# A change to a kernel

A Trainium2 kernel in raw Bass. Each change is traced through the code before it is run; then its result is given, and at the end why.

## The inputs

From the reference program:

~~~python
kernel_name = 'mk_decoder_preln_d1_seqx_r8_ec0aa5'
~~~

The reference program's inputs, by name, type and shape:

~~~text
x: float32 [2, 256, 256]
ctx_2048: float32 [2, 512, 256]
mask_BxS2_bk0: bool [2, 512]
L0_attn_Wq: float32 [256, 256]
L0_attn_bq: float32 [256]
L0_attn_Wk: float32 [256, 256]
L0_attn_bk: float32 [256]
L0_attn_Wv: float32 [256, 256]
L0_attn_bv: float32 [256]
L0_attn_Wo: float32 [256, 256]
L0_attn_bo: float32 [256]
L0_ffn_router_weight: float32 [16, 256]
L0_ffn_router_bias: float32 [16]
L0_ffn_gate_up_proj: float32 [16, 256, 512]
L0_ffn_gate_up_proj_bias: float32 [16, 512]
L0_ffn_down_proj: float32 [16, 256, 256]
L0_ffn_down_proj_bias: float32 [16, 256]
~~~

## The kernel

This version passes the check below. Parts that the changes do not touch are left out, as marked.

~~~python
import math
from contextlib import ExitStack
import concourse.bass as bass
from concourse import mybir
F32 = mybir.dt.float32
F32R = mybir.dt.float32r
BF16 = mybir.dt.bfloat16
U8 = mybir.dt.uint8
ALU = mybir.AluOpType
ACT = mybir.ActivationFunctionType
AX = mybir.AxisListType
P = 128
B, S, D = 2, 256, 256
M = 512
H, DH = 16, 16
E, F = 16, 256
TOP_K = 4
T = B * S
NC = T // P
QC = S // P
KD = D // P
KM = M // P
HG = 4
NG = H // HG
G8 = P // DH
BLK = 3
HP = 32
EPS = 1e-5
ALPHA, LIMIT = 1.702, 7.0
GLU_MAX = LIMIT / (1.0 + math.exp(-ALPHA * LIMIT))
NEG = -1e30
HUGE = 3e38
GU = 2 * F * KD
DW = D * KD
def decoder_layer(nc, x_d, ctx_d, ctxT_d, wqkv_d, wo_d, params_d, rows_d, mask_d, dbias_d, we_d, out_d):
    ctx = ExitStack()
    with ctx:
        def sb(name, shape, dt=F32):
            return ctx.enter_context(nc.sbuf_tensor(name, shape, dt))
        def sem(name):
            return ctx.enter_context(nc.semaphore(name))
        PS = ctx.enter_context(nc.psum_tensor("PS", [P, 8, 512], F32))
        first_use = ExitStack()
        x = first_use.enter_context(nc.sbuf_tensor("x", [P, NC, D], F32))
        ctxT = first_use.enter_context(nc.sbuf_tensor("ctxT", [P, B * KD, M], F32))
        wqkv = first_use.enter_context(nc.sbuf_tensor("wqkv", [P, 3, KD, D], F32))
        first_use.close()
        keys_high0 = sb("keys_high0", [P, KD, M], F32R)
        keys_low = sb("keys_low", [P, B * KD, M], F32R)
        keys_high1 = sb("keys_high1", [P, KD, M], F32R)
        rest_of_wqkv = sb("rest_of_wqkv", [P, KD, D])
        ctx_sb = sb("ctx_sb", [P, B * KM, D])
        wo = sb("wo", [P, KD, D])
        params = sb("params", [P, 4 + 4 * E + KD * E])
        rows = sb("rows", [P, 2 * D + E])
        mask8 = sb("mask8", [P, B * M], U8)
        dbias = sb("dbias", [E, D])
        raw_g = [sb(f"raw_g{i}", [P, GU]) for i in range(2)]
        raw_w = [sb(f"raw_w{i}", [P, DW]) for i in range(2)]
        bq, bk = params[:, 0:2], params[:, 2:4]
        gub = params[:, 4:4 + 4 * E].rearrange("p (e g m) -> p e g m", e=E, g=2)
        routerT = params[:, 4 + 4 * E:].rearrange("p (k e) -> p k e", k=KD)
        bv_b, bo_b, rb_b = rows[:, 0:D], rows[:, D:2 * D], rows[:, 2 * D:]
        ident = sb("ident", [P, P])
        causal = sb("causal", [P, BLK * P])
        headmask = sb("headmask", [P, G8])
# ... lines 67 to 110 left out
        sel_eq = sb("sel_eq", [P, NC, E])
        sel = sb("sel", [P, NC, E])
        dlog = sb("dlog", [P, NC, E])
        elog = sb("elog", [P, NC, E])
        root = sb("root", [P, NC, E])
        esel = sb("esel", [P, NC, E])
        etot = sb("etot", [P, NC])
        erec = sb("erec", [P, NC])
        score = sb("score", [P, NC, E])
        scoreT = sb("scoreT", [E, T])
        XH = sb("XH", [P, KD, T], F32R)
        XL = sb("XL", [P, KD, T], F32R)
        WHg = [sb(f"WHg{i}", [P, KD, 2, F], F32R) for i in range(2)]
        WLg = [sb(f"WLg{i}", [P, KD, 2, F], F32R) for i in range(2)]
        WHd = [sb(f"WHd{i}", [P, KD, D], F32R) for i in range(2)]
        WLd = [sb(f"WLd{i}", [P, KD, D], F32R) for i in range(2)]
        HH = [sb(f"HH{i}", [P, KD, T], F32R) for i in range(2)]
        HL = [sb(f"HL{i}", [P, KD, T], F32R) for i in range(2)]
        bup1 = sb("bup1", [P, E, 2])
# ... lines 130 to 141 left out
        param_in, row_in, ctx_in, ctxT_in, wo_in, mask_in, dbias_in = (
            sem(n) for n in ("param_in", "row_in", "ctx_in", "ctxT_in", "wo_in", "mask_in", "dbias_in"))
# ... lines 144 to 147 left out
        bn_done, stat_done, rstd_done, xn_done = sem("bn_done"), sem("stat_done"), sem("rstd_done"), sem("xn_done")
# ... lines 149 to 164 left out
        xpt_done, xav_done, x3_done = sem("xpt_done"), sem("xav_done"), sem("x3_done")
        xh_done, xl_done = sem("xh_done"), sem("xl_done")
        kh_done, kl_done, qh_done, ql_done = (sem(n) for n in ("kh_done", "kl_done", "qh_done", "ql_done"))
        logit_ps, dlog_done, elog_done, score_done = sem("logit_ps"), sem("dlog_done"), sem("elog_done"), sem("score_done")
        scoreT_ps, scoreT_done, dbias_ps = sem("scoreT_ps"), sem("scoreT_done"), sem("dbias_ps")
        whg_done, wlg_done, whd_done, wld_done = sem("whg_done"), sem("wlg_done"), sem("whd_done"), sem("wld_done")
        gu_done, glu_done, up_done, upc_done = (sem(n) for n in ("gu_done", "glu_done", "up_done", "upc_done"))
        hid_done, hh_done, hl_done, y_done, acc_done = (
            sem(n) for n in ("hid_done", "hh_done", "hl_done", "y_done", "acc_done"))
        out_done = sem("out_done")
        XS_BANK, XT_BANK, XV_BANK = (7, 2, 4, 5), (3, 4, 6, 3), (1, 2, 4, 5)
        NV = 2 * B * NG
        Q_BANK = (2, 7)
        TAIL = 2 * NG + 3
        block = ctx.enter_context(nc.Block())
        def wait(eng, s, value):
            if not isinstance(value, int) or value > 0:
                eng.wait_ge(s, value)
        LAST = E - 1
        LAST_BANK = (6, 6, 7, 0)
        PARTS = [(b, m) for b in range(B) for m in range(KD)]
        def all_experts(eng, body, last):
            for e in (0, 1):
                body(e, e, 0)
            with eng.Fori(1, E // 2 - 1) as pair:
                for slot in (0, 1):
                    body(pair * 2 + slot, slot, pair)
            body(LAST - 1, 0, LAST // 2)
            last()
# ... lines 194 to 196 left out
        def _(sp):
            for c in (0, 2):
                sp.dma_start(x[:, c, :], xv[:, c, :]).then_inc(x_in[c], 16)
            for j in (1, 0, 2):
                sp.dma_start(wqkv[:, j], wqkv_d[:, j]).then_inc(qkv_in[j], 16)
            sp.dma_start(rows[:, :], rows_d.rearrange("(a n) -> a n", a=1).to_broadcast([P, 2 * D + E])).then_inc(row_in, 16)
            for e in range(2):
                sp.dma_start(raw_g[e][:, :], we_d[e, :, 0:GU]).then_inc(raw_g_in[e], 16)
                sp.dma_start(raw_w[e][:, :], we_d[e, :, GU:]).then_inc(raw_w_in[e], 16)
            sp.dma_start(wo[:, :, :], wo_d).then_inc(wo_in, 16)
            sp.dma_start(mask8[:, :], mask_d.rearrange("(a n) -> a n", a=1).to_broadcast([P, B * M])).then_inc(mask_in, 16)
            sp.dma_start(ctxT[:, :, :], ctxT_d).then_inc(ctxT_in, 16)
            sp.dma_start(ctx_sb[:, :, :], ctx_d.rearrange("b (c p) d -> p (b c) d", p=P)).then_inc(ctx_in, 16)
            sp.dma_start(dbias[:, :], dbias_d).then_inc(dbias_in, 16)
            with sp.Fori(1, E // 2) as pair:
                for slot in (0, 1):
                    sp.wait_ge(wlg_done, pair * 2 + slot - 1)
                    expert = we_d[bass.ts(pair * 2 + slot, 1)].rearrange("e p n -> p (e n)")
                    sp.dma_start(raw_g[slot][:, :], expert[:, 0:GU]).then_inc(raw_g_in[slot], 16)
                    sp.wait_ge(wld_done, pair * 2 + slot - 1)
                    sp.dma_start(raw_w[slot][:, :], expert[:, GU:]).then_inc(raw_w_in[slot], 16)
            for c in range(NC):
                sp.wait_ge(acc_done, NC * E + c + 1)
                sp.dma_start(ov[:, c, :], acc[:, c, :]).then_inc(out_done, 16)
            sp.wait_ge(out_done, 16 * NC)
        @block.gpsimd
        def _(pool):
            step = [0]
            def link(ins):
                step[0] += 1
                ins.then_inc(const_step, 1)
                pool.wait_ge(const_step, step[0])
            g = nc.gpsimd
            g.memset(warm[:, :], 0.0).then_inc(warm_done, 1)
# ... lines 231 to 233 left out
            g.affine_select(out=ident[:, :], in_=ident[:, :], compare_op=ALU.not_equal, fill=1.0, base=0,
                            pattern=[[-1, P]], channel_multiplier=1).then_inc(ident_done, 1)
            link(g.memset(headmask[:, :], -DH ** -0.25))
            link(g.affine_select(out=headmask[:, :], in_=headmask[:, :], compare_op=ALU.is_ge, fill=0.0, base=0,
                                 pattern=[[-DH, G8]], channel_multiplier=1))
            g.affine_select(out=headmask[:, :], in_=headmask[:, :], compare_op=ALU.is_ge, fill=0.0, base=DH - 1,
                            pattern=[[DH, G8]], channel_multiplier=-1).then_inc(mask_done, 1)
            link(g.memset(causal[:, :], 0.0))
            for cols in (slice(0, P), slice(2 * P, BLK * P)):
                g.affine_select(out=causal[:, cols], in_=causal[:, cols], compare_op=ALU.is_ge, fill=-NEG, base=0,
                                pattern=[[-1, P]], channel_multiplier=1).then_inc(causal_done, 1)
            g.memset(ones_f[:, :], 1.0)
            g.memset(vp[:, :, :, DH:HP], 1.0)
            def rstds(n):
                chunks = slice((n - 1) % B * QC, (n - 1) % B * QC + QC)
                pool.wait_ge(stat_done, n + 1)
                g.tensor_tensor(rstd[:, chunks], ve[:, chunks], half[:, chunks], ALU.pow).then_inc(rstd_done, 1)
            pool.wait_ge(row_in, 16)
            for c in range(NC):
                pool.wait_ge(x_in[c], 16)
                i = g.tensor_tensor(xb[:, c, :], x[:, c, :], bo_b, ALU.add)
            i.then_inc(xb_done, 1)
            def low_gate_up(e, slot):
                wait(pool, whg_done, e + 1)
                wait(pool, gu_done, (e - 1) * 4)
                g.tensor_tensor(WLg[slot][:, :, :, :].rearrange("p k g f -> p (k g f)"), raw_g[slot][:, :],
                                WHg[slot][:, :, :, :].rearrange("p k g f -> p (k g f)").bitcast(F32), ALU.subtract
                                ).then_inc(wlg_done, 1)
            def low_down(e, slot):
                wait(pool, whd_done, e + 1)
                wait(pool, y_done, (e - 1) * 2)
                g.tensor_tensor(WLd[slot][:, :, :].rearrange("p k d -> p (k d)"), raw_w[slot][:, :],
                                WHd[slot][:, :, :].rearrange("p k d -> p (k d)").bitcast(F32), ALU.subtract
                                ).then_inc(wld_done, 1)
            def low_keys(m):
                pool.wait_ge(kh_done, m + 1)
                g.tensor_tensor(kl[m], kT[:, m, :], kh[m].bitcast(F32), ALU.subtract).then_inc(kl_done, 1)
            def masks():
                def linked(ins):
                    step[0] += 1
                    ins.then_inc(const_step, 1)
                    pool.wait_ge(const_step, step[0])
                pool.wait_ge(mask_in, 16)
                linked(g.tensor_copy(pen[:, :], mask8[:, :]))
                pool.wait_ge(valid_done, B)
                for b in range(B):
                    g.tensor_scalar(pen[:, b * M:(b + 1) * M], pen[:, b * M:(b + 1) * M], valid[:, b:b + 1], -NEG,
                                    ALU.subtract, ALU.mult).then_inc(pen_done, 1)
            def split_router():
                pool.wait_ge(param_in, 16)
                g.tensor_copy(rth, routerT).then_inc(router_high, 1)
                pool.wait_ge(router_high, 1)
                g.tensor_tensor(rtl, routerT, rth.bitcast(F32), ALU.subtract).then_inc(router_low, 1)
            def split_keys(b):
                pool.wait_ge(ctxT_in, 16)
                if b == 1:
                    pool.wait_ge(v_ps, NC)
                raw = ctxT[:, b * KD:(b + 1) * KD, :]
                g.tensor_copy(cth[b], raw).then_inc(cth_done, 1)
                pool.wait_ge(cth_done, b + 1)
                g.tensor_tensor(ctl[b], raw, cth[b].bitcast(F32), ALU.subtract).then_inc(ctl_done, 1)
            def high_gate_up(e):
                pool.wait_ge(raw_g_in[e], 16)
                g.tensor_copy(WHg[e][:, :, :, :].rearrange("p k g f -> p (k g f)"), raw_g[e][:, :]).then_inc(whg_done, 1)
            def high_down(e):
                pool.wait_ge(raw_w_in[e], 16)
                g.tensor_copy(WHd[e][:, :, :].rearrange("p k d -> p (k d)"), raw_w[e][:, :]).then_inc(whd_done, 1)
            low_keys(0)
            low_keys(1)
            high_gate_up(0)
            low_gate_up(0, 0)
            high_down(0)
            low_down(0, 0)
            high_gate_up(1)
            low_gate_up(1, 1)
            split_router()
            split_keys(0)
            masks()
            split_keys(1)
            for n in range(1, 5):
                rstds(n)
            def expert(e, slot, pair):
                if not isinstance(e, int) or e + 2 < E:
                    low_gate_up(e + 2, slot)
                if not isinstance(e, int) or e + 1 < LAST:
                    low_down(e + 1, 1 - slot)
            def last():
                pass
            all_experts(pool, expert, last)
        @block.scalar
        def _(act):
            a = nc.scalar
# ... lines 326 to 336 left out
            def high_gate_up(e, slot, pair):
                act.wait_ge(raw_g_in[slot], pair * 16 + 16)
                wait(act, gu_done, (e - 1) * 4)
                a.activation(WHg[slot][:, :, :, :].rearrange("p k g f -> p (k g f)"), raw_g[slot][:, :], ACT.Copy
                             ).then_inc(whg_done, 1)
            def high_down(e, slot, pair):
                act.wait_ge(raw_w_in[slot], pair * 16 + 16)
                wait(act, y_done, (e - 1) * 2)
                a.activation(WHd[slot][:, :, :].rearrange("p k d -> p (k d)"), raw_w[slot][:, :], ACT.Copy
                             ).then_inc(whd_done, 1)
            def high_keys(m):
                act.wait_ge(k_done, m + 1)
                a.activation(kh[m], kT[:, m, :], ACT.Copy).then_inc(kh_done, 1)
            def high_queries(m):
                act.wait_ge(q_done, m + 1)
                for r in range(2):
                    i = a.activation(qh[m][:, r], q2[m][:, r], ACT.Copy)
                i.then_inc(qh_done, 1)
# ... lines 355 to 357 left out
            def exps(v):
                for j in range(2):
                    act.wait_ge(max_done, 2 * v + j + 1)
                    if v >= 2:
                        act.wait_ge(pT_done, 2 * v + j - 3)
                    for qc, cols in ((0, slice(0, P)), (1, slice(P, BLK * P))):
                        i = a.activation(pr[:, v % 2, j, cols], masked[:, v % 2, j, cols], ACT.Exp,
                                         bias=nmax[:, v % 2, j, qc:qc + 1], scale=-1.0)
                    i.then_inc(exp_done, 1)
            def context_exp(c):
                act.wait_ge(xbias_done, c + 1)
                a.activation(xp[c % 2], xp[c % 2], ACT.Exp, bias=xbias[:, c:c + 1], scale=xscale[:, c:c + 1],
                             accum_out=xsum[:, c:c + 1]).then_inc(xexp_done, 1)
            def context_take(c):
                act.wait_ge(xpT_done, c + 1)
                if c >= 2:
                    act.wait_ge(xav_done, c - 1)
                a.activation(xpt[c % 2].rearrange("p h q -> p (h q)"), PS[:, XT_BANK[c], :], ACT.Copy
                             ).then_inc(xpt_done, 1)
            def turned(bank, tokens):
                n = tokens.stop - tokens.start
                return PS[:, bank, 0:KD * n].rearrange("p (k n) -> p k n", k=KD)
            def high_tokens(bank, n, tokens, done):
                act.wait_ge(lnT_done, n)
                a.activation(XH[:, :, tokens], turned(bank, tokens), ACT.Copy).then_inc(done, 1)
            for v in range(NV + 2):
# ... lines 384 to 408 left out
                if v == TAIL:
                    act.wait_ge(lnT_done, 3)
                    a.activation(attT[:, :, 0:S], turned(7, slice(0, S)), ACT.Copy).then_inc(attT_done[0], 1)
                if v == NV:
                    context_exp(0)
            context_take(0)
            context_exp(1)
            def take_chunk(dst, c, bank, n, done):
                act.wait_ge(lnT_done, n)
                a.activation(dst[:, :, c * P:(c + 1) * P], PS[:, bank, 0:KD * P].rearrange("p (k n) -> p k n", k=KD), ACT.Copy
                             ).then_inc(done, 1)
            take_chunk(attT, 2, 7, 5, attT_done[1])
            take_chunk(attT, 3, 0, 6, attT_done[1])
            context_take(1)
            high_tokens(7, 7, slice(S, S + P), yh_done)
            high_tokens(3, 8, slice(S + P, T), yh_done)
            context_exp(2)
            context_exp(3)
            act.wait_ge(xs_done, 2)
            context_take(2)
            context_take(3)
            high_tokens(0, 9, slice(0, S), xh_done)
            a.preload_act_table_set("gelu_apprx_sigmoid_and_others")
            act.wait_ge(xs_done, NC)
            high_tokens(6, 10, slice(S, S + P), xh_done)
            high_tokens(4, 11, slice(S + P, T), xh_done)
            act.wait_ge(dlog_done, 1)
            a.activation(elog[:, :, :], dlog[:, :, :], ACT.Tanh, scale=0.125).then_inc(elog_done, 1)
            def expert(e, slot, pair):
                def take(m):
                    act.wait_ge(gu_done, e * 4 + (2 * m + 1))
                    wait(act, hid_done, e * 2 + (m - 1))
                    a.activation(glu[:, m, :], PS[:, 2 * m, :], ACT.Gelu_apprx_sigmoid, bias=gub[:, bass.ds(e, 1), 0, m]
                                 ).then_inc(glu_done, 1)
                    act.wait_ge(gu_done, e * 4 + (2 * m + 2))
                    a.activation(upc[:, m, :], PS[:, 2 * m + 1, :], ACT.Identity, bias=bup1[:, bass.ds(e, 1), m]
                                 ).then_inc(up_done, 1)
                def high(m):
                    act.wait_ge(hid_done, e * 2 + (m + 1))
                    wait(act, y_done, (e - 1) * 2)
                    a.activation(HH[slot][:, m, :], hid[:, m, :], ACT.Copy).then_inc(hh_done, 1)
                take(0)
                take(1)
                high(0)
                high(1)
                if not isinstance(e, int) or e + 2 < E:
                    high_gate_up(e + 2, slot, pair + 1)
                if not isinstance(e, int) or e + 1 < LAST:
                    high_down(e + 1, 1 - slot, pair + slot)
            def last():
                def take(b, m):
                    half_ = slice(b * S, (b + 1) * S)
                    act.wait_ge(gu_done, LAST * 4 + 2 * m + 1)
                    act.wait_ge(hid_done, LAST * KD)
                    a.activation(glu[:, m, half_], PS[:, 2 * m, half_], ACT.Gelu_apprx_sigmoid, bias=gub[:, LAST, 0, m:m + 1]
                                 ).then_inc(glu_done, 1)
                    act.wait_ge(gu_done, LAST * 4 + 2 * m + 2)
                    a.activation(upc[:, m, half_], PS[:, 2 * m + 1, half_], ACT.Identity, bias=bup1[:, LAST, m:m + 1]
                                 ).then_inc(up_done, 1)
                for b in range(B):
                    for m in range(KD):
                        take(b, m)
            all_experts(act, expert, last)
        @block.vector
        def _(dve):
            v_ = nc.vector
            step = [0]
            def link(ins):
                step[0] += 1
                ins.then_inc(dve_step, 1)
                dve.wait_ge(dve_step, step[0])
            def row_stats(src, c):
                v_.bn_stats(stats[:, c, :], src[:, c, :]).then_inc(bn_done, 1)
            def variances(n, chunks):
                dve.wait_ge(bn_done, NC + n * QC)
                for c in chunks:
                    i = v_.bn_aggr(mv[:, c, :], stats[:, c, :])
                link(i)
                cs = slice(chunks[0], chunks[-1] + 1)
                v_.tensor_scalar(ve[:, cs], mv[:, cs, 1], EPS, None, ALU.add).then_inc(stat_done, 1)
            def normalise(src, n, chunks):
                dve.wait_ge(rstd_done, n + 1)
                for c in chunks:
                    v_.tensor_scalar(xn[:, c, :], src[:, c, :], mv[:, c, 0:1], rstd[:, c:c + 1], ALU.subtract, ALU.mult
                                     ).then_inc(xn_done, 1)
# ... lines 494 to 503 left out
            def take_keys(m):
                dve.wait_ge(k_ps, m + 1)
                v_.tensor_scalar(kT[:, m, :], PS[:, 4 + m, :], bk[:, m:m + 1], DH ** -0.25, ALU.add, ALU.mult
                                 ).then_inc(k_done, 1)
            def take_queries(m):
                dve.wait_ge(q_ps, m + 1)
                for r in range(2):
                    i = v_.tensor_scalar(qpar[:, m, r, :], PS[:, Q_BANK[m], :], bq[:, m:m + 1], parity[:, r:r + 1], ALU.add, ALU.mult)
                i.then_inc(q_done, 1)
            def low_queries(m):
                dve.wait_ge(qh_done, m + 1)
                v_.tensor_tensor(ql[m], q2[m], qh[m].bitcast(F32), ALU.subtract).then_inc(ql_done, 1)
            dve.wait_ge(mask_done, 1)
            v_.tensor_reduce(parity[:, :], headmask[:, :].rearrange("p (i r) -> p r i", r=2), AX.X, ALU.add).then_inc(parity_done, 1)
            dve.wait_ge(parity_done, 1)
            dve.wait_ge(param_in, 16)
# ... lines 520 to 524 left out
            def take_values(b):
                for c in range(b * QC, (b + 1) * QC):
                    dve.wait_ge(v_ps, c // 2 * 2 + 2)
                    v_.tensor_tensor(vp[:, c, :, 0:DH], PS[:, 6 + c // 2, (c % 2) * D:(c % 2 + 1) * D].rearrange("p (h d) -> p h d", d=DH),
                                     bv_b.rearrange("p (h d) -> p h d", d=DH), ALU.add).then_inc(v_done, 1)
            take_values(0)
            def outputs(b, qc, bank):
                dve.wait_ge(back_done, b * QC + qc + 1)
                heads = PS[:, bank, :].rearrange("p (h i) -> p h i", i=HP)
                link(v_.reciprocal(rsum[:, qc, :], heads[:, :, DH]))
                v_.tensor_tensor(att[:, b * QC + qc, :].rearrange("p (h i) -> p h i", i=DH), heads[:, :, 0:DH],
                                 rsum[:, qc, :].unsqueeze(2).to_broadcast([P, H, DH]), ALU.mult).then_inc(att_done, 1)
            def residual(b, j, place):
                dve.wait_ge(proj_done, b * QC + j + 1)
                link(v_.tensor_tensor(x2[:, b * QC + j, :], place, xb[:, b * QC + j, :], ALU.add))
                row_stats(x2, b * QC + j)
            def centre(b):
                cs = slice(b * QC, (b + 1) * QC)
                dve.wait_ge(bn_done, NC + (b + 1) * QC)
                for c in range(b * QC, (b + 1) * QC):
                    i = v_.bn_aggr(mv[:, c, :], stats[:, c, :])
                link(i)
                v_.tensor_scalar(ve[:, cs], mv[:, cs, 1], EPS, None, ALU.add).then_inc(stat_done, 1)
                for c in range(b * QC, (b + 1) * QC):
                    v_.tensor_scalar(xn[:, c, :], x2[:, c, :], mv[:, c, 0:1], None, ALU.subtract).then_inc(xn_done, 1)
            def context_scale(b):
                cs = slice(b * QC, (b + 1) * QC)
                dve.wait_ge(rstd_done, b + 2)
                link(v_.tensor_scalar(xscale[:, cs], rstd[:, cs], D ** -0.5, None, ALU.mult))
            def context_max(c):
                dve.wait_ge(xs_done, c + 1)
                if c >= 2:
                    dve.wait_ge(xpT_done, c - 1)
                link(v_.tensor_tensor_reduce(out=xp[c % 2], in0=PS[:, XS_BANK[c], :], in1=pen[:, c // QC * M:(c // QC + 1) * M],
                                             scale=1.0, scalar=-HUGE, op0=ALU.add, op1=ALU.max, accum_out=xmax[:, c:c + 1]))
                v_.tensor_scalar(xbias[:, c:c + 1], xmax[:, c:c + 1], -1.0, xscale[:, c:c + 1], ALU.mult, ALU.mult
                                 ).then_inc(xbias_done, 1)
            def context_weight(c):
                dve.wait_ge(xexp_done, c + 1)
                link(v_.reciprocal(xrec[:, c:c + 1], xsum[:, c:c + 1]))
                link(v_.tensor_tensor(xrv[:, c:c + 1], xrec[:, c:c + 1], valid[:, c // QC:c // QC + 1], ALU.mult))
            def context_out(c):
                dve.wait_ge(xav_done, c + 1)
                v_.scalar_tensor_tensor(out=x3[:, c, :], in0=PS[:, XV_BANK[c], 0:D], scalar=xrv[:, c:c + 1],
                                        in1=x2[:, c, :], op0=ALU.mult, op1=ALU.add).then_inc(x3_done, 1)
            def context_stats(c):
                dve.wait_ge(x3_done, c + 1)
                row_stats(x3, c)
            def low_tokens(bank, high, n, tokens, done):
                dve.wait_ge(high, n)
                count = tokens.stop - tokens.start
                v_.tensor_tensor(XL[:, :, tokens], PS[:, bank, 0:KD * count].rearrange("p (k n) -> p k n", k=KD),
                                 XH[:, :, tokens].bitcast(F32), ALU.subtract).then_inc(done, 1)
            for v in range(NV + 2):
                if v == 0:
# ... lines 580 to 673 left out
            dve.wait_ge(elog_done, 1)
            v_.tensor_scalar(root[:, :, :], elog[:, :, :], -1.0, 1.0, ALU.mult, ALU.add)
            link(v_.tensor_tensor(within[:, :, :], rank[:, :, :], need[:, :].unsqueeze(2).to_broadcast([P, NC, E]), ALU.is_le))
            v_.reciprocal(esel[:, :, :], root[:, :, :])
            link(v_.tensor_tensor(sel_eq[:, :, :], eq[:, :, :], within[:, :, :], ALU.mult))
            v_.scalar_tensor_tensor(out=root[:, :, :], in0=elog[:, :, :], scalar=1.0, in1=esel[:, :, :], op0=ALU.add, op1=ALU.mult)
            link(v_.tensor_tensor(sel[:, :, :], sel_eq[:, :, :], gt[:, :, :], ALU.add))
            link(v_.tensor_tensor(esel[:, :, :], root[:, :, :], root[:, :, :], ALU.mult))
            link(v_.tensor_tensor(elog[:, :, :], esel[:, :, :], esel[:, :, :], ALU.mult))
            link(v_.tensor_tensor(esel[:, :, :], elog[:, :, :], sel[:, :, :], ALU.mult))
            link(v_.tensor_reduce(etot[:, :], esel[:, :, :], AX.X, ALU.add))
            link(v_.reciprocal(erec[:, :], etot[:, :]))
            v_.tensor_tensor(score[:, :, :], esel[:, :, :], erec[:, :].unsqueeze(2).to_broadcast([P, NC, E]), ALU.mult
                             ).then_inc(score_done, 1)
            def weighted_sum(e, slot, chunks):
                for c in chunks:
                    if c % 2 == 0:
                        dve.wait_ge(y_done, e * 2 + (c // 2 + 1))
                    dve.wait_ge(acc_done, e * NC + (c + 1))
                    v_.scalar_tensor_tensor(out=acc[:, c, :], in0=PS[:, 4 + 2 * slot + c // 2, (c % 2) * D:(c % 2 + 1) * D],
                                            scalar=score[:, c, bass.ds(e, 1)], in1=acc[:, c, :], op0=ALU.mult, op1=ALU.add
                                            ).then_inc(acc_done, 1)
            def expert(e, slot, pair):
                def product(m):
                    dve.wait_ge(up_done, e * 2 + (m + 1))
                    v_.tensor_scalar(upc[:, m, :], upc[:, m, :], 1.0 - LIMIT, 1.0 + LIMIT, ALU.max, ALU.min).then_inc(upc_done, 1)
                    dve.wait_ge(glu_done, e * 2 + (m + 1))
                    dve.wait_ge(upc_done, e * 2 + (m + 1))
                    wait(dve, hl_done, e * 2 + (m - 1))
                    v_.scalar_tensor_tensor(out=hid[:, m, :], in0=glu[:, m, :], scalar=GLU_MAX, in1=upc[:, m, :],
                                            op0=ALU.min, op1=ALU.mult).then_inc(hid_done, 1)
                def low(m):
                    dve.wait_ge(hh_done, e * 2 + (m + 1))
                    v_.tensor_tensor(HL[slot][:, m, :], hid[:, m, :], HH[slot][:, m, :].bitcast(F32), ALU.subtract
                                     ).then_inc(hl_done, 1)
                product(0)
                product(1)
                low(0)
                if isinstance(e, int) and e == 0:
                    dve.wait_ge(scoreT_ps, 1)
                    v_.tensor_copy(scoreT[:, :], PS[0:E, 5, :]).then_inc(scoreT_done, 1)
                    low(1)
                    for c in range(NC):
                        dve.wait_ge(dbias_ps, c // 2 * 2 + 2)
                        v_.tensor_tensor(acc[:, c, :], PS[:, 6 + c // 2, (c % 2) * D:(c % 2 + 1) * D], x3[:, c, :], ALU.add
                                         ).then_inc(acc_done, 1)
                else:
                    low(1)
                    weighted_sum(e - 1, 1 - slot, range(NC))
            def last():
                first = LAST * KD + 1
                def product(b, m):
                    half_, n = slice(b * S, (b + 1) * S), b * KD + m
                    dve.wait_ge(up_done, first + n)
                    v_.tensor_scalar(upc[:, m, half_], upc[:, m, half_], 1.0 - LIMIT, 1.0 + LIMIT, ALU.max, ALU.min
                                     ).then_inc(upc_done, 1)
                    dve.wait_ge(glu_done, first + n)
                    dve.wait_ge(upc_done, first + n)
                    dve.wait_ge(hl_done, LAST * KD)
                    v_.scalar_tensor_tensor(out=hid[:, m, half_], in0=glu[:, m, half_], scalar=GLU_MAX, in1=upc[:, m, half_],
                                            op0=ALU.min, op1=ALU.mult).then_inc(hid_done, 1)
                for b in range(B):
                    for m in range(KD):
                        product(b, m)
                weighted_sum(LAST - 1, 0, range(NC))
                for c in range(NC):
                    dve.wait_ge(y_done, LAST * 2 + max(c, 1))
                    dve.wait_ge(acc_done, LAST * NC + c + 1)
                    v_.scalar_tensor_tensor(out=acc[:, c, :], in0=PS[:, LAST_BANK[c], (c % 2) * D:(c % 2 + 1) * D],
                                            scalar=score[:, c, LAST:E], in1=acc[:, c, :], op0=ALU.mult, op1=ALU.add
                                            ).then_inc(acc_done, 1)
            all_experts(dve, expert, last)
        @block.tensor
        def _(pe):
            t = nc.tensor
            def transposes(src, b, bank, ready, count):
                for j in range(QC):
                    pe.wait_ge(ready, count - QC + j + 1)
                    for k in range(KD):
                        i = t.transpose(PS[:, bank, (k * 2 + j) * P:(k * 2 + j + 1) * P],
                                        src[:, b * QC + j, k * P:(k + 1) * P], ident[:, :])
                i.then_inc(lnT_done, 1)
            def turn_chunk(src, c, bank):
                for k in range(KD):
                    i = t.transpose(PS[:, bank, k * P:(k + 1) * P], src[:, c, k * P:(k + 1) * P], ident[:, :])
                i.then_inc(lnT_done, 1)
            pe.wait_ge(warm_done, 1)
            def keep_warm(bank, n):
                for _ in range(n):
                    t.matmul(PS[:, bank, :], warm[:, 0:P], warm[:, :], start=True, stop=True)
# ... lines 764 to 767 left out
            def project_heads(j, m, bank, done):
                for b in range(B):
                    pe.wait_ge(xT_done[b], 1)
                    for k in range(KD):
                        i = t.matmul(PS[:, bank, b * S:(b + 1) * S], wqkv[:, j, k, m * P:(m + 1) * P], xT[:, k, b * S:(b + 1) * S],
                                     start=(k == 0), stop=(k == KD - 1))
                i.then_inc(done, 1)
# ... lines 775 to 779 left out
            def project_values(b):
                for c in range(b * QC, (b + 1) * QC):
                    for k in range(KD):
                        i = t.matmul(PS[:, 6 + c // 2, (c % 2) * D:(c % 2 + 1) * D], xT[:, k, c * P:(c + 1) * P], wqkv[:, 2, k, :],
                                     start=(k == 0), stop=(k == KD - 1))
                    i.then_inc(v_ps, 1)
# ... lines 786 to 810 left out
            def turn(v):
                for j in range(2):
                    pe.wait_ge(exp_done, 2 * v + j + 1)
                    for n in range(BLK):
                        i = t.transpose(PS[:, 2 * (v % 3) + j, n * P:(n + 1) * P], pr[:, v % 2, j, n * P:(n + 1) * P], ident[:, :])
                    i.then_inc(pT_done, 1)
# ... lines 817 to 831 left out
            def turn_back(b, qc, bank):
                pe.wait_ge(o_done, (b + 1) * NG)
                for hg in range(NG):
                    i = t.transpose(PS[:, bank, hg * P:(hg + 1) * P], osum[:, hg, b * S + qc * P:b * S + (qc + 1) * P], ident[:, :])
                i.then_inc(back_done, 1)
            def project(b, places):
                for j in range(QC):
                    c = b * QC + j
                    pe.wait_ge(attT_done[b], 1 if b == 0 else j + 1)
                    for k in range(KD):
                        i = t.matmul(places[j], attT[:, k, c * P:(c + 1) * P], wo[:, k, :],
                                     start=(k == 0), stop=(k == KD - 1))
                    i.then_inc(proj_done, 1)
            def context_scores(c):
                b = c // QC
                pe.wait_ge(yl_done, 1 if b == 0 else c)
                pe.wait_ge(ctl_done, b + 1)
                n = 0
                for k in range(KD):
                    for xx, w in ((XH, cth), (XL, cth), (XH, ctl)):
                        i = t.matmul(PS[:, XS_BANK[c], :], xx[:, k, c * P:(c + 1) * P], w[b][:, k, :],
                                     start=(n == 0), stop=(n == 3 * KD - 1))
                        n += 1
                i.then_inc(xs_done, 1)
            def context_turn(c):
                pe.wait_ge(xexp_done, c + 1)
                for j in range(KM):
                    i = t.transpose(PS[:, XT_BANK[c], j * P:(j + 1) * P], xp[c % 2][:, j * P:(j + 1) * P], ident[:, :])
                i.then_inc(xpT_done, 1)
            def context_values(c, blocks=range(KM)):
                pe.wait_ge(xpt_done, c + 1)
                for j in blocks:
                    i = t.matmul(PS[:, XV_BANK[c], 0:D], xpt[c % 2][:, j, :], ctx_sb[:, (c // QC) * KM + j, :],
                                 start=(j == 0), stop=(j == KM - 1))
                if KM - 1 in blocks:
                    i.then_inc(xav_done, 1)
            def logits_of(count, chunks):
                pe.wait_ge(router_low, 1)
                pe.wait_ge(xl_done, count)
                for c in chunks:
                    for k in range(KD):
                        t.matmul(PS[:, 7, c * 2 * E:(c + 1) * 2 * E], XH[:, k, c * P:(c + 1) * P], router_parts[:, k, :],
                                 start=(k == 0), stop=False)
                        i = t.matmul(PS[:, 7, c * 2 * E:c * 2 * E + E], XL[:, k, c * P:(c + 1) * P], rth[:, k, :],
                                     start=False, stop=(k == KD - 1))
                i.then_inc(logit_ps, 1)
# ... lines 878 to 918 left out
            context_values(0, range(KM // 2, KM))
            context_values(1, range(0, KM // 2))
            for j in range(QC):
                pe.wait_ge(xn_done, NC + QC + j + 1)
                turn_chunk(xn, QC + j, (7, 3)[j])
            context_values(1, range(KM // 2, KM))
            context_scores(2)
            context_scores(3)
            context_turn(2)
            transposes(xn, 0, 0, xn_done, NC + 3 * QC)
            context_turn(3)
            context_values(2)
            context_values(3)
            logits_of(1, (0, 1))
            def first_gate_up(b, m):
                if m == 0:
                    pe.wait_ge(wlg_done, 1)
                    pe.wait_ge(xl_done, 1 if b == 0 else 3)
                for part in range(2):
                    n = 0
# ... lines 939 to 948 left out
                turn_chunk(xn, QC + j, (6, 4)[j])
            first_gate_up(0, 1)
            logits_of(2, (2,))
            logits_of(3, (3,))
            first_gate_up(1, 0)
            first_gate_up(1, 1)
            def turn_scores():
                pe.wait_ge(score_done, 1)
                for c in range(NC):
                    i = t.transpose(PS[0:E, 5, c * P:(c + 1) * P], score[:, c, :], ident[:, :])
                i.then_inc(scoreT_ps, 1)
            def gate_up(e, slot):
                pe.wait_ge(wlg_done, e + 1)
                for m in range(2):
                    for part in range(2):
                        wait(pe, glu_done if part == 0 else up_done, e * 2 + (m - 1))
                        n = 0
                        for k in range(KD):
                            for w, xx in ((WHg, XH), (WHg, XL), (WLg, XH)):
                                i = t.matmul(PS[:, 2 * m + part, :], w[slot][:, k, part, m * P:(m + 1) * P], xx[:, k, :],
                                             start=(n == 0), stop=(n == 3 * KD - 1))
                                n += 1
                        i.then_inc(gu_done, 1)
                    if m == 0 and isinstance(e, int) and e == 1:
                        turn_scores()
            def down(e, slot):
                pe.wait_ge(hl_done, e * 2 + 2)
                pe.wait_ge(wld_done, e + 1)
                wait(pe, acc_done, e * NC)
                for c in range(NC):
                    n = 0
                    for k in range(KD):
                        for hh, w in ((HH, WHd), (HL, WHd), (HH, WLd)):
                            i = t.matmul(PS[:, 4 + 2 * slot + c // 2, (c % 2) * D:(c % 2 + 1) * D], hh[slot][:, k, c * P:(c + 1) * P],
                                         w[slot][:, k, :], start=(n == 0), stop=(n == 3 * KD - 1))
                            n += 1
                    if c % 2 == 1:
                        i.then_inc(y_done, 1)
            def weighted_biases():
                pe.wait_ge(scoreT_done, 1)
                pe.wait_ge(dbias_in, 16)
                for c in range(NC):
                    t.matmul(PS[:, 6 + c // 2, (c % 2) * D:(c % 2 + 1) * D], scoreT[:, c * P:(c + 1) * P], dbias[:, :], start=True, stop=True
                             ).then_inc(dbias_ps, 1)
            def both(e, slot, pair):
                if not isinstance(e, int) or e + 1 < E:
                    gate_up(e + 1, 1 - slot)
                if isinstance(e, int) and e == 0:
                    weighted_biases()
                down(e, slot)
            def last():
                pe.wait_ge(raw_w_in[1], 16 * E // 2)
                weights = raw_w[1][:, :].rearrange("p (k d) -> p k d", k=KD)
                for c in range(NC):
                    if c % QC == 0:
                        pe.wait_ge(hid_done, LAST * KD + (c // QC + 1) * KD)
                        pe.wait_ge(acc_done, LAST * NC - NC + QC + c)
                    for k in range(KD):
                        i = t.matmul(PS[:, LAST_BANK[c], (c % 2) * D:(c % 2 + 1) * D], hid[:, k, c * P:(c + 1) * P],
                                     weights[:, k, :], start=(k == 0), stop=(k == KD - 1))
                    if c >= 1:
                        i.then_inc(y_done, 1)
            all_experts(pe, both, last)
def kernel(**inputs):
# ... lines 1013 to 1016 left out
    def rows_in(w):
        return w.reshape(-1, P, w.shape[-1]).transpose(1, 0, 2)
# ... lines 1019 to 1027 left out
    down = a["L0_ffn_down_proj"].reshape(E, KD, P, D).transpose(0, 2, 1, 3).reshape(E, P, DW)
# ... lines 1029 to 1036 left out
    args = [nc.dram_tensor(n, v.shape, mybir.dt.from_np(v.dtype), kind="ExternalInput").ap() for n, v in arrays.items()]
    out = nc.dram_tensor("out_d", (B, S, D), F32, kind="ExternalOutput").ap()
# ... lines 1039 to 1042 left out
~~~

## The check

Each version is built for the chip and then run in the instruction-level simulator with its race detector on. The run must end, and the outputs must be finite and agree with the reference within bounds. A version can fail by a data race, a semaphore race, a deadlock, NaN or inf, wrong values, a read of memory that it has not written, or a refusal by the build. The simulator fills memory that was never written with NaN and refuses most reads of bytes that still belong to an earlier tile.

## Change 1, to the kernel above

~~~diff
--- before.py
+++ after.py
@@ -32,6 +32,7 @@
 HUGE = 3e38
 GU = 2 * F * KD
 DW = D * KD
+ROWS3 = 2 * 32 + E
 def decoder_layer(nc, x_d, ctx_d, ctxT_d, wqkv_d, wo_d, params_d, rows_d, mask_d, dbias_d, we_d, out_d):
     ctx = ExitStack()
     with ctx:
@@ -54,7 +55,10 @@
         params = sb("params", [P, 4 + 4 * E + KD * E])
         rows = sb("rows", [P, 2 * D + E])
         mask8 = sb("mask8", [P, B * M], U8)
-        dbias = sb("dbias", [E, D])
+        dbias = sb("dbias", [ROWS3, D])
+        dbias_high = sb("dbias_high", [ROWS3, D], F32R)
+        dbias3 = sb("dbias3", [ROWS3, D], F32R)
+        low_rows = sb("low_rows", [ROWS3, 1])
         raw_g = [sb(f"raw_g{i}", [P, GU]) for i in range(2)]
         raw_w = [sb(f"raw_w{i}", [P, DW]) for i in range(2)]
         bq, bk = params[:, 0:2], params[:, 2:4]
@@ -117,7 +121,8 @@
         etot = sb("etot", [P, NC])
         erec = sb("erec", [P, NC])
         score = sb("score", [P, NC, E])
-        scoreT = sb("scoreT", [E, T])
+        score3 = sb("score3", [P, NC, ROWS3])
+        scoreT = sb("scoreT", [ROWS3, T], F32R)
         XH = sb("XH", [P, KD, T], F32R)
         XL = sb("XL", [P, KD, T], F32R)
         WHg = [sb(f"WHg{i}", [P, KD, 2, F], F32R) for i in range(2)]
@@ -172,6 +177,7 @@
         hid_done, hh_done, hl_done, y_done, acc_done = (
             sem(n) for n in ("hid_done", "hh_done", "hl_done", "y_done", "acc_done"))
         out_done = sem("out_done")
+        dbias_zero, dbias_split, score3_zero, score_parts = (sem(n) for n in ("dbias_zero", "dbias_split", "score3_zero", "score_parts"))
         XS_BANK, XT_BANK, XV_BANK = (7, 2, 4, 5), (3, 4, 6, 3), (1, 2, 4, 5)
         NV = 2 * B * NG
         Q_BANK = (2, 7)
@@ -207,7 +213,9 @@
             sp.dma_start(mask8[:, :], mask_d.rearrange("(a n) -> a n", a=1).to_broadcast([P, B * M])).then_inc(mask_in, 16)
             sp.dma_start(ctxT[:, :, :], ctxT_d).then_inc(ctxT_in, 16)
             sp.dma_start(ctx_sb[:, :, :], ctx_d.rearrange("b (c p) d -> p (b c) d", p=P)).then_inc(ctx_in, 16)
-            sp.dma_start(dbias[:, :], dbias_d).then_inc(dbias_in, 16)
+            sp.wait_ge(dbias_zero, 1)
+            for block in range(3):
+                sp.dma_start(dbias[block * 32:block * 32 + E, :], dbias_d).then_inc(dbias_in, 16)
             with sp.Fori(1, E // 2) as pair:
                 for slot in (0, 1):
                     sp.wait_ge(wlg_done, pair * 2 + slot - 1)
@@ -244,6 +252,10 @@
                                 pattern=[[-1, P]], channel_multiplier=1).then_inc(causal_done, 1)
             g.memset(ones_f[:, :], 1.0)
             g.memset(vp[:, :, :, DH:HP], 1.0)
+            g.memset(dbias[:, :], 0.0).then_inc(dbias_zero, 1)
+            link(g.memset(low_rows[:, :], -1.0))
+            link(g.memset(low_rows[0:64, :], 0.0))
+            g.memset(score3[:, :, :], 0.0).then_inc(score3_zero, 1)
             def rstds(n):
                 chunks = slice((n - 1) % B * QC, (n - 1) % B * QC + QC)
                 pool.wait_ge(stat_done, n + 1)
@@ -310,8 +322,16 @@
             split_keys(0)
             masks()
             split_keys(1)
-            for n in range(1, 5):
-                rstds(n)
+            rstds(1)
+            pool.wait_ge(dbias_in, 48)
+            g.tensor_copy(dbias_high[:, :], dbias[:, :]).then_inc(dbias_split, 1)
+            pool.wait_ge(dbias_split, 1)
+            g.tensor_scalar(dbias_high[:, :], dbias_high[:, :].bitcast(F32), low_rows[:, 0:1], None, ALU.mult).then_inc(dbias_split, 1)
+            pool.wait_ge(dbias_split, 2)
+            g.tensor_tensor(dbias3[:, :], dbias[:, :], dbias_high[:, :].bitcast(F32), ALU.add).then_inc(dbias_split, 1)
+            rstds(2)
+            rstds(3)
+            rstds(4)
             def expert(e, slot, pair):
                 if not isinstance(e, int) or e + 2 < E:
                     low_gate_up(e + 2, slot)
@@ -426,8 +446,8 @@
             context_exp(3)
             act.wait_ge(xs_done, 2)
             context_take(2)
+            high_tokens(0, 9, slice(0, S), xh_done)
             context_take(3)
-            high_tokens(0, 9, slice(0, S), xh_done)
             a.preload_act_table_set("gelu_apprx_sigmoid_and_others")
             act.wait_ge(xs_done, NC)
             high_tokens(6, 10, slice(S, S + P), xh_done)
@@ -683,8 +703,12 @@
             link(v_.tensor_tensor(esel[:, :, :], elog[:, :, :], sel[:, :, :], ALU.mult))
             link(v_.tensor_reduce(etot[:, :], esel[:, :, :], AX.X, ALU.add))
             link(v_.reciprocal(erec[:, :], etot[:, :]))
-            v_.tensor_tensor(score[:, :, :], esel[:, :, :], erec[:, :].unsqueeze(2).to_broadcast([P, NC, E]), ALU.mult
-                             ).then_inc(score_done, 1)
+            link(v_.tensor_tensor(score[:, :, :], esel[:, :, :], erec[:, :].unsqueeze(2).to_broadcast([P, NC, E]), ALU.mult))
+            dve.wait_ge(score3_zero, 1)
+            high, low_, again = (score3[:, :, n * 32:n * 32 + E] for n in range(3))
+            link(v_.tensor_copy(high.bitcast(F32R), score[:, :, :]))
+            v_.tensor_tensor(low_, score[:, :, :], high, ALU.subtract)
+            v_.tensor_copy(again, high).then_inc(score_done, 1)
             def weighted_sum(e, slot, chunks):
                 for c in chunks:
                     if c % 2 == 0:
@@ -710,9 +734,9 @@
                 product(1)
                 low(0)
                 if isinstance(e, int) and e == 0:
+                    low(1)
                     dve.wait_ge(scoreT_ps, 1)
-                    v_.tensor_copy(scoreT[:, :], PS[0:E, 5, :]).then_inc(scoreT_done, 1)
-                    low(1)
+                    v_.tensor_copy(scoreT[:, :], PS[0:ROWS3, 6, :]).then_inc(scoreT_done, 1)
                     for c in range(NC):
                         dve.wait_ge(dbias_ps, c // 2 * 2 + 2)
                         v_.tensor_tensor(acc[:, c, :], PS[:, 6 + c // 2, (c % 2) * D:(c % 2 + 1) * D], x3[:, c, :], ALU.add
@@ -925,8 +949,8 @@
             context_scores(2)
             context_scores(3)
             context_turn(2)
+            context_turn(3)
             transposes(xn, 0, 0, xn_done, NC + 3 * QC)
-            context_turn(3)
             context_values(2)
             context_values(3)
             logits_of(1, (0, 1))
@@ -955,7 +979,7 @@
             def turn_scores():
                 pe.wait_ge(score_done, 1)
                 for c in range(NC):
-                    i = t.transpose(PS[0:E, 5, c * P:(c + 1) * P], score[:, c, :], ident[:, :])
+                    i = t.transpose(PS[0:ROWS3, 6, c * P:(c + 1) * P], score3[:, c, :], ident[:, :])
                 i.then_inc(scoreT_ps, 1)
             def gate_up(e, slot):
                 pe.wait_ge(wlg_done, e + 1)
@@ -969,8 +993,8 @@
                                              start=(n == 0), stop=(n == 3 * KD - 1))
                                 n += 1
                         i.then_inc(gu_done, 1)
-                    if m == 0 and isinstance(e, int) and e == 1:
-                        turn_scores()
+                if isinstance(e, int) and e == 1:
+                    turn_scores()
             def down(e, slot):
                 pe.wait_ge(hl_done, e * 2 + 2)
                 pe.wait_ge(wld_done, e + 1)
@@ -986,16 +1010,16 @@
                         i.then_inc(y_done, 1)
             def weighted_biases():
                 pe.wait_ge(scoreT_done, 1)
-                pe.wait_ge(dbias_in, 16)
+                pe.wait_ge(dbias_split, 3)
                 for c in range(NC):
-                    t.matmul(PS[:, 6 + c // 2, (c % 2) * D:(c % 2 + 1) * D], scoreT[:, c * P:(c + 1) * P], dbias[:, :], start=True, stop=True
+                    t.matmul(PS[:, 6 + c // 2, (c % 2) * D:(c % 2 + 1) * D], scoreT[:, c * P:(c + 1) * P], dbias3[:, :], start=True, stop=True
                              ).then_inc(dbias_ps, 1)
             def both(e, slot, pair):
                 if not isinstance(e, int) or e + 1 < E:
                     gate_up(e + 1, 1 - slot)
+                down(e, slot)
                 if isinstance(e, int) and e == 0:
                     weighted_biases()
-                down(e, slot)
             def last():
                 pe.wait_ge(raw_w_in[1], 16 * E // 2)
                 weights = raw_w[1][:, :].rearrange("p (k d) -> p k d", k=KD)
~~~

### Trace

1. The hunks in order.
- Constant `ROWS3 = 2 * 32 + 16 = 80`.
- SBUF: `dbias` grows to 80 partitions. New are `dbias_high`, `dbias3` (F32R, 80 x 256), `low_rows` (80 x 1) and `score3` (128 x 4 x 80). `scoreT` becomes 80 x 512 F32R.
- Semaphores: `dbias_zero`, `dbias_split`, `score3_zero`, `score_parts`.
- SP: a wait on `dbias_zero`, then three loads at partitions 0, 32 and 64 on `dbias_in`.
- Pool, early: memsets of `dbias`, `low_rows` and `score3`.
- Pool, late: three `dbias` operations between `rstds(1)` and `rstds(2)`.
- Act: `high_tokens(0, 9, ...)` moves before `context_take(3)`.
- DVE: the score is split into three blocks of `score3`. `low(1)` moves before the scoreT copy, which now reads bank 6.
- PE: `context_turn(3)` moves before `transposes(xn, 0, 0, ...)`. `turn_scores` moves to the end of `gate_up(1)` and to bank 6. `down(0)` moves before `weighted_biases`.

2. Python names. `for block in range(3)` makes `block` local to the SP function. The decorators such as `@block.gpsimd` look it up in the outer function, so nothing is shadowed there. In the DVE function, `high` becomes a local name; `low_tokens` has its own parameter `high`, and the printed DVE functions do not call another `high`. `score_parts` is never used, which does no harm.

3. Loading of `dbias`. Is the zero fill ordered with the DMAs? Pool does `g.memset(dbias[:, :], 0.0).then_inc(dbias_zero, 1)`, and SP waits for 1 before issuing. Each DMA adds 16, and Pool waits `dbias_in` 48, the full sum. The Trainium skill's page on DMA warns that two transfers in flight on one semaphore make intermediate values ambiguous, but 48 needs all three. The rows are 0..15, 32..47 and 64..79, all within 80. Rows 16..31 and 48..63 keep zeros, and the memset reaches Pool's reads through SP's wait and the DMA count. Before this memset, Pool has no printed wait on anything SP issues later than it, so SP is released.

4. Pool arithmetic. `link(g.memset(low_rows[:, :], -1.0))` is waited on before `low_rows[0:64, :]` is written, and that is linked too. `step` stays a single running counter, later used by `masks()`. The copy to `dbias_high` is waited at `dbias_split` 1, the scaling at 2, and PE waits 3 after the add. Each Pool read thus has a wait, although every row stays with its own core anyway. Result: for rows 0..63, `dbias_high` becomes 0 and `dbias3` is dbias rounded. For rows 64..79, `dbias_high` is -high and `dbias3` is dbias - high. Operands are all in SBUF, so Pool may touch them. F32R outputs with F32 bitcast inputs match the form used in `low_keys`.

5. Is Pool delayed into a cycle? The `dbias_in` wait needs only SP's queue, where all prior printed loads are issued without waits. `rstds(2)` then follows. No dependency returns to PE or DVE.

6. DVE score split. `score` is linked. `score3_zero` is waited before the writes. `high.bitcast(F32R)` covers columns 0..15 of each chunk and is linked, so `low_` and `again` read finished values. `low_` has no increment of its own; only `again` increments `score_done`. Can PE read `low_` early? The PSUM page of the Trainium skill says the VectorE queue is strict FIFO, and its VectorE page says a following operation does not start until the pipe empties, though one that is not held starts earlier. The completion of `again` therefore comes after `low_`. Blocks 32..47 and 64..79 lie inside 80, and the gaps hold memset zeros.

7. Numerics. scoreT rows are high, low, high; `dbias3` rows are high, high, low. The contraction over 80 gives high*high + low*high + high*low, which drops only low*low. Unused rows are zero times zero, never NaN. The transpose input is 128 x 80, output 80 x 128 in F32, a legal width. The matmul has K=80, M=128, N=256 with both operands F32R: one half-bank each.

8. Bank 6 at `turn_scores`. Who used it last? `context_turn(2)` wrote it (XT_BANK[2] = 6), then `turn_chunk(xn, QC + j, (6, 4)[j])`, read by Act `high_tokens(6, 10, ...)` and a DVE low part. The XL pass follows `xh_done`, and PE has waited `xl_done` 3 in `first_gate_up(1, 0)`. Its body is partly left out, but the `m == 0` wait is printed. All bank 6 readers are finished. Concurrent Act reads of expert 0 lie in banks 0 to 3.

9. Release of bank 6. DVE waits `scoreT_ps` 1, copies all 512 columns (four transposes wrote them), and increments `scoreT_done`. `weighted_biases` waits for that before writing banks 6 and 7. DVE then adds bank 6 at `dbias_ps` 2 while PE writes bank 7, and bank 7 at 4. `down(1, 1)` writes 6 and 7 only after `acc_done` 4, when all four adds are complete.

10. `down(0, 0)` now precedes the biases and writes banks 4 and 5. Bank 4's last token readers are covered by `xl_done` 3. Bank 5's `context_out(3)` precedes the last x3 statistics and normalisation, on which that same chunk depends. Bank 5 no longer holds the scores, so no copy is pending there.

11. Cycle around expert 0? PE `gate_up(1)` needs `wlg_done` 2 (Pool early), and glu/up counts 1 then 2. Act `take(0)` and `take(1)` for e=0 need only gu counts 1..4 from `first_gate_up`. PE then needs `score_done`, made before DVE's expert 0. `down(0)` waits `hl_done` 2. DVE now runs `low(0)`, `low(1)`, then waits for scores, so 2 is reached; Act's `high(1)` needs only `hid_done` 2. `weighted_biases` then needs `scoreT_done`, available since `scoreT_ps` was posted before `down(0)`. No cycle closes. Later experts, including the middle trips e=2..13, and the last are unchanged, as e is 1 as an integer only once.

12. Context reorder on PE. `context_turn(3)` waits `xexp_done` 4. Act runs `context_exp(3)` before any of the moved items, needing DVE `context_max(3)`, hence `xs_done` 4 and `xpT_done` 2. Could DVE need the transposes first? They feed lnT 9, then Act's `high_tokens(0, 9)`, which already stood behind `context_exp(3)`; DVE needing it earlier would be circular in the passing order. Bank 3 is free: `context_scores(3)` waited `yl_done` 3, covering the reader of that bank.

13. Context reorder on Act. `high_tokens(0, 9)` waits lnT 9, from transposes with `xn_done` 9 and 10. In the former order these came before turn(3), so xn 10 cannot depend on it. Then `context_take(3)` waits `xpT_done` 4, already posted, and `xav_done` 2. PE's `context_values(2)` needs xpt 3, given before. `context_values(3)` waits xpt 4, so bank 3 is read before `first_gate_up` reuses it.

14. Space. Growth is about 1024 + 1024 + 4 + 1280 bytes per partition, near 3.3 KB plus padding; `dbias` and `scoreT` keep their free sizes. Declarations are left out, so the total cannot be formed. This remains a residual doubt.

15. Weighing. The riskiest new access is the transpose into bank 6 and its reuse for biases; the `xl_done` 3 wait and `pe.wait_ge(scoreT_done, 1)` close it. No printed line leads to a failure, so a pass is forecast, with space and the unseen DVE order as the remaining risks.

Verdict before the run: it passes the check (chance of passing: 82 in 100).

### Result

The version passed the check.

## Why change 1 passed

A near version failed with a data race:

~~~text
RaceCondition: Serialization hazard (Pool instruction with Q7 core 4 reading SBUF partitions 64-79 then Pool instruction with Q7 core 0 reading SBUF partitions 64-79): the earlier instruction is Pool instruction #42 and engine Pool is only synchronized with Pool instructions through #40 when the current instruction issues; two Q7 cores both reading, or both writing, the same 16 SBUF partitions at the same time can corrupt data and hang the Pool engine (seen on trn2 hardware). Make the Pool engine wait for the earlier instruction's completion before it issues the current one.
Earlier instruction:
[cut]
~~~

From that version to this one (the hunks that bear on the fault; 4 others are left out):

~~~diff
--- before.py
+++ after.py
@@ -59,4 +59,5 @@
         dbias_high = sb("dbias_high", [ROWS3, D], F32R)
         dbias3 = sb("dbias3", [ROWS3, D], F32R)
+        low_rows = sb("low_rows", [ROWS3, 1])
         raw_g = [sb(f"raw_g{i}", [P, GU]) for i in range(2)]
         raw_w = [sb(f"raw_w{i}", [P, DW]) for i in range(2)]
@@ -253,4 +254,6 @@
             g.memset(vp[:, :, :, DH:HP], 1.0)
             g.memset(dbias[:, :], 0.0).then_inc(dbias_zero, 1)
+            link(g.memset(low_rows[:, :], -1.0))
+            link(g.memset(low_rows[0:64, :], 0.0))
             g.memset(score3[:, :, :], 0.0).then_inc(score3_zero, 1)
             def rstds(n):
@@ -322,9 +325,9 @@
             rstds(1)
             pool.wait_ge(dbias_in, 48)
-            g.tensor_copy(dbias3[0:64, :], dbias[0:64, :]).then_inc(dbias_split, 1)
-            g.tensor_copy(dbias_high[64:ROWS3, :], dbias[64:ROWS3, :]).then_inc(dbias_split, 1)
+            g.tensor_copy(dbias_high[:, :], dbias[:, :]).then_inc(dbias_split, 1)
+            pool.wait_ge(dbias_split, 1)
+            g.tensor_scalar(dbias_high[:, :], dbias_high[:, :].bitcast(F32), low_rows[:, 0:1], None, ALU.mult).then_inc(dbias_split, 1)
             pool.wait_ge(dbias_split, 2)
-            g.tensor_tensor(dbias3[64:ROWS3, :], dbias[64:ROWS3, :], dbias_high[64:ROWS3, :].bitcast(F32), ALU.subtract
-                            ).then_inc(dbias_split, 1)
+            g.tensor_tensor(dbias3[:, :], dbias[:, :], dbias_high[:, :].bitcast(F32), ALU.add).then_inc(dbias_split, 1)
             rstds(2)
             rstds(3)
~~~

The weakest place is the third `dbias` block, rows 64 to 79, because it needs other arithmetic than rows 0 to 63. The near version gave it instructions of its own, such as `g.tensor_copy(dbias_high[64:ROWS3, :], dbias[64:ROWS3, :])`. The deciding rule is in the message: two Q7 cores must not both read, or both write, the same 16 partitions at once. Cores are counted from the operand's start, so an operand starting at 64 gives partitions 64-79 to core 0, while one starting at 0 gives them to core 4.

The message does not name the operations. The earlier one is likely the `ALU.pow` in `rstds(1)`, since the copy of `dbias[0:64, :]` does not reach partition 64. The wait `pool.wait_ge(dbias_in, 48)` counts SP's loads. Through `dbias_zero` it covers the early `dbias` memset, but it says nothing about a Pool instruction issued after that, such as the one in `rstds(1)`.

This version uses `[:, :]` in the copy, the scaling and the add. All start at 0, so core 4 serves partitions 64-79 each time, as in `rstds`. `low_rows` supplies the row difference: 0 below row 64 and -1 from it. Its own memsets, whole and `[0:64, :]`, also start at 0. The other hunks of change 1 split the scores, move them to bank 6 and reorder work; the message, which is about two Pool instructions reading SBUF, does not concern them.

The trace in hindsight. Step 4 decided it, with the remark "every row stays with its own core anyway". That holds because all the new Pool operands start at partition 0. It came as an aside: the added operations were never compared with the neighbouring `rstds(1)`, and the final step named bank 6 as the riskiest access. Step 8 rested partly on left-out reader lines, and step 12 inferred DVE's order from the passing order. Step 6 inferred the completion order of `low_` and `again` from queue order and pipe emptying, without the page's warning that the DRAIN is not a data-visibility fence. The pass settles space and the unseen DVE order for the simulator; nothing here was run on a chip.

To carry over. When a change adds Pool instructions on a partition sub-range, work out from each operand's start which Q7 core serves each 16 partitions, and compare it with the preceding Pool instructions that no Pool wait covers.
